# A change to a kernel

A Trainium2 kernel in Tile for eight cores. Each change is traced through the code before it is run; then its result is given, and at the end why.

## The inputs

From the reference program:

~~~python
kernel_name = 'mk_adaln_d2_jaxref_r8_11a483'
~~~

The reference program's inputs, by name, type and shape, before any split over the cores:

~~~text
L0_attn_inputs: bfloat16 [8, 1024, 128]
L0_attn_Wq: bfloat16 [128, 32]
L0_attn_Wk: bfloat16 [128, 32]
L0_attn_Wvdown: bfloat16 [128, 32]
L0_attn_Wvup: bfloat16 [32, 128]
L0_ffn_Wg: bfloat16 [128, 128]
L0_ffn_bg: bfloat16 [128]
L0_ffn_We: bfloat16 [8, 128, 128]
L0_ffn_be: bfloat16 [8, 128]
L0_c: bfloat16 [8, 128]
L0_wmod: bfloat16 [128, 768]
L1_attn_Wq: bfloat16 [128, 128]
L1_attn_Wk: bfloat16 [128, 128]
L1_attn_Wv: bfloat16 [128, 128]
L1_attn_Wout: bfloat16 [128, 128]
L1_attn_bout: bfloat16 [128]
L1_ffn_W1: bfloat16 [8, 512, 128]
L1_ffn_b1: bfloat16 [8, 512]
L1_ffn_W2: bfloat16 [8, 128, 512]
L1_ffn_b2: bfloat16 [8, 128]
L1_c: bfloat16 [8, 128]
L1_wmod: bfloat16 [128, 768]
~~~

## The kernel

This version passes the check below.

~~~python
import numpy as np
import concourse.bass as bass
import concourse.tile as tile
from concourse import mybir
F32 = mybir.dt.float32
BF = mybir.dt.bfloat16
F16 = mybir.dt.float16
U32 = mybir.dt.uint32
ALU = mybir.AluOpType
ACTF = mybir.ActivationFunctionType
AX = mybir.AxisListType
ALL8 = ("core_a", "core_b", "hbm")
NEG = -1e30
EPS = 1e-5
def input_shard_spec():
    return {
        "L0_attn_inputs": (ALL8, None, None),
        "L0_c": (ALL8, None),
        "L1_c": (ALL8, None),
        "L1_ffn_W1": (ALL8, None, None),
        "L1_ffn_b1": (ALL8, None),
        "L1_ffn_W2": (ALL8, None, None),
        "L1_ffn_b2": (ALL8, None),
    }
def _constants():
    ident = np.eye(128, dtype=np.float32)
    cmask = np.where(np.arange(128)[None, :] > np.arange(128)[:, None], NEG, 0.0).astype(np.float32)
    iota8 = np.tile(np.arange(8, dtype=np.float32), (128, 1))
    hm = (np.arange(128)[:, None] // 8 == np.arange(16)[None, :]).astype(np.float32)
    return np.concatenate([ident, cmask, iota8, hm], 1).astype(np.float32)
def kernel(tc, ins, outs):
    nc = tc.nc
    out = outs[0]
    V, S, P, T = nc.vector, nc.scalar, nc.gpsimd, nc.tensor
    consts_np = _constants()
    NC = consts_np.shape[1]
    ctab = nc.inline_tensor(consts_np)
    with (
        tc.sbuf_pool(name="w", bufs=1) as w,
        tc.sbuf_pool(name="big", bufs=1) as big,
        tc.sbuf_pool(name="wk", bufs=4) as wk,
        tc.sbuf_pool(name="pp", bufs=4) as pp,
        tc.psum_pool(name="ps", bufs=1) as ps,
    ):
        mode = {"start": True, "n": 0}
        def mt(dt=F32):
            cols = 512 if dt == F32 else 1024
            if mode["start"]:
                mode["n"] += 1
                if mode["n"] % 4:
                    return ps.tile([128, cols], dt, name="mx", tag="mx", bufs=6, offset=4096)
            return ps.tile([128, cols], dt, name="m", tag="m", bufs=2, offset=0)
        S.preload_act_table_set("natural_log_exp_and_others")
        x = big.tile([128, 8, 128], BF, name="x")
        cst = w.tile([128, NC], F32, name="cst")
        csil = w.tile([128, 2], BF, name="csil")
        wm = [w.tile([128, 768], BF, name=f"wm{i}") for i in range(2)]
        xin = ins["L0_attn_inputs"][0].rearrange("(c p) d -> p c d", p=128)
        nc.sync.dma_start(out=x[:, 0:4, :], in_=xin[:, 0:4, :])
        nc.scalar.dma_start(out=wm[0][:], in_=ins["L0_wmod"][:])
        nc.sync.dma_start(out=csil[:, 0:1], in_=ins["L0_c"][:].rearrange("a p -> p a"))
        nc.scalar.dma_start(out=cst[:], in_=ctab[:])
        nc.sync.dma_start(out=x[:, 4:8, :], in_=xin[:, 4:8, :])
        nc.sync.dma_start(out=csil[:, 1:2], in_=ins["L1_c"][:].rearrange("a p -> p a"))
        wq0 = w.tile([128, 96], BF, name="wq0")
        nc.gpsimd.dma_start(out=wq0[:, 0:32], in_=ins["L0_attn_Wq"][:])
        nc.gpsimd.dma_start(out=wq0[:, 32:64], in_=ins["L0_attn_Wk"][:])
        nc.gpsimd.dma_start(out=wq0[:, 64:96], in_=ins["L0_attn_Wvdown"][:])
        wvup = w.tile([32, 128], BF, name="wvup")
        nc.gpsimd.dma_start(out=wvup[:], in_=ins["L0_attn_Wvup"][:])
        wgb = w.tile([128, 128], BF, name="wgb")
        nc.sync.dma_start(out=wgb[:], in_=ins["L0_ffn_Wg"][:])
        we = w.tile([128, 8, 128], BF, name="we")
        nc.sync.dma_start(out=we[:], in_=ins["L0_ffn_We"][:].rearrange("e d f -> d e f"))
        bgp = w.tile([128, 128], BF, name="bgp")
        bep = w.tile([128, 128], BF, name="bep")
        P.memset(bgp[:], 0.0)
        P.memset(bep[:], 0.0)
        nc.gpsimd.dma_start(out=bgp[0:1, :], in_=ins["L0_ffn_bg"][:].rearrange("(a b) -> a b", a=1))
        nc.gpsimd.dma_start(out=bep[0:8, :], in_=ins["L0_ffn_be"][:])
        wl1 = w.tile([128, 4, 128], BF, name="wl1")
        for n, k in enumerate(("Wq", "Wk", "Wv", "Wout")):
            nc.sync.dma_start(out=wl1[:, n, :], in_=ins["L1_attn_" + k][:])
        nc.sync.dma_start(out=wm[1][:], in_=ins["L1_wmod"][:])
        bout = w.tile([128, 128], BF, name="bout")
        nc.sync.dma_start(out=bout[:], in_=ins["L1_attn_bout"][:].rearrange("(a b) -> a b", a=1).to_broadcast([128, 128]))
        b2b = w.tile([128, 128], BF, name="b2b")
        nc.sync.dma_start(out=b2b[:], in_=ins["L1_ffn_b2"][:].to_broadcast([128, 128]))
        w1 = w.tile([128, 4, 128], BF, name="w1")
        nc.sync.dma_start(out=w1[:], in_=ins["L1_ffn_W1"][0].rearrange("(n p) h -> p n h", p=128))
        w2 = w.tile([128, 512], BF, name="w2")
        nc.sync.dma_start(out=w2[:], in_=ins["L1_ffn_W2"][0])
        b1 = w.tile([128, 4], BF, name="b1")
        nc.sync.dma_start(out=b1[:], in_=ins["L1_ffn_b1"][:].rearrange("a (n p) -> p (a n)", p=128))
        identf = cst[:, 0:128]
        cmf = cst[:, 128:256]
        iota8 = cst[:, 256:264]
        hmf = cst[:, 264:280]
        identb = w.tile([128, 128], BF, name="identb")
        V.tensor_copy(identb[:], identf)
        identh = w.tile([128, 128], F16, name="identh")
        V.tensor_copy(identh[:], identf)
        cmb = w.tile([128, 128], BF, name="cmb")
        V.tensor_copy(cmb[:], cmf)
        onesb = w.tile([128, 128], BF, name="onesb")
        V.memset(onesb[:], 1.0)
        e0 = w.tile([128, 128], BF, name="e0")
        V.memset(e0[:], 0.0)
        V.memset(e0[0:1, :], 1.0)
        epst = w.tile([128, 1], F32, name="epst")
        V.memset(epst[:], EPS)
        mhalf = w.tile([128, 1], F32, name="mhalf")
        V.memset(mhalf[:], -0.5)
        m8p = w.tile([128, 4, 128], BF, name="m8p")
        P.memset(m8p[:], 0.0)
        def ln_stats(src, n, tag, act):
            mv = wk.tile([128, n, 2], F32, name="mv" + tag)
            for c in range(n):
                st = wk.tile([128, 6], F32, name="st" + tag)
                V.bn_stats(st[:], src(c))
                V.bn_aggr(mv[:, c, :], st[:])
            rs = wk.tile([128, n], F32, name="rs" + tag)
            if act:
                S.activation(rs[:], mv[:, :, 1], ACTF.Ln, bias=epst[:])
                S.activation(rs[:], rs[:], ACTF.Exp, scale=-0.5)
            else:
                P.tensor_scalar(rs[:], mv[:, :, 1], EPS, 1.0, op0=ALU.add, op1=ALU.mult)
                P.tensor_tensor(rs[:], rs[:], mhalf[:, 0:1].to_broadcast([128, n]), op=ALU.pow)
            return mv, rs
        sil = w.tile([128, 2], F32, name="sil")
        colm, gate = [], []
        def silu(l):
            sl = slice(l, l + 1)
            S.activation(sil[:, sl], csil[:, sl], ACTF.Exp, scale=-1.0)
            V.tensor_scalar(sil[:, sl], sil[:, sl], 1.0, None, op0=ALU.add)
            V.reciprocal(sil[:, sl], sil[:, sl])
            V.tensor_tensor(sil[:, sl], sil[:, sl], csil[:, sl], op=ALU.mult)
        def modulation(l):
            wmf = w.tile([128, 768], F32, name=f"wmf{l}")
            if l == 0:
                S.copy(wmf[:], wm[l][:])
            else:
                P.tensor_copy(wmf[:], wm[l][:])
            pm = mt()
            for n, k in enumerate((0, 1, 3, 4)):
                T.matmul(pm[:, n:n + 1], lhsT=wmf[:, 128 * k:128 * k + 128], rhs=sil[:, l:l + 1], start=True, stop=True)
            cm = w.tile([128, 4], F32, name=f"colm{l}")
            V.tensor_copy(cm[:, 0:4:2], pm[:, 0:4:2])
            V.tensor_scalar(cm[:, 1:4:2], pm[:, 1:4:2], 1.0, None, op0=ALU.add)
            colm.append(cm)
            silb = w.tile([128, 128], F32, name=f"silb{l}")
            V.tensor_copy(silb[:], sil[:, l:l + 1].to_broadcast([128, 128]))
            pg = mt()
            T.matmul(pg[:, 0:128], lhsT=silb[:], rhs=wmf[:, 256:384], start=True, stop=True)
            T.matmul(pg[:, 128:256], lhsT=silb[:], rhs=wmf[:, 640:768], start=True, stop=True)
            g = w.tile([128, 256], F32, name=f"gate{l}")
            sg = wk.tile([128, 256], F32, name="sg")
            V.tensor_scalar(sg[:], pg[:, 0:256], 0.0, 2.0, op0=ALU.is_ge, op1=ALU.mult)
            V.tensor_scalar(sg[:], sg[:], -1.0, None, op0=ALU.add)
            V.tensor_tensor(g[:], pg[:, 0:256], sg[:], op=ALU.mult)
            V.scalar_tensor_tensor(g[:], g[:], 0.25, sg[:], op0=ALU.max, op1=ALU.mult)
            gate.append(g)
        silu(0)
        modulation(0)
        wq3 = w.tile([128, 96], F32, name="wq3")
        wk3 = w.tile([128, 96], F32, name="wk3")
        P.tensor_copy(wq3[:].rearrange("p (r d) -> p r d", r=3), wq0[:, 0:32].rearrange("p (r d) -> p r d", r=1).to_broadcast([128, 3, 32]))
        P.tensor_copy(wk3[:].rearrange("p (r d) -> p r d", r=3), wq0[:, 32:64].rearrange("p (r d) -> p r d", r=1).to_broadcast([128, 3, 32]))
        pw0 = mt(BF)
        T.transpose(pw0[0:32, 0:128], wq0[:, 64:96], identb[:])
        wvdT = w.tile([32, 128], BF, name="wvdT")
        V.tensor_copy(wvdT[:], pw0[0:32, 0:128])
        pwc = mt()
        T.matmul(pwc[:, 0:128], lhsT=wvdT[:], rhs=wvup[:], start=True, stop=True)
        wc = w.tile([128, 128], F32, name="wc")
        V.tensor_tensor(wc[:], pwc[:, 0:128], gate[0][:, 0:128], op=ALU.mult)
        hT = big.tile([128, 1024], F32, name="hT")
        Qst = big.tile([96, 1024], BF, name="Qst")
        Kst = big.tile([96, 1024], BF, name="Kst")
        Vh = big.tile([128, 8, 128], BF, name="Vh")
        Vl = big.tile([128, 8, 128], BF, name="Vl")
        for half in range(2):
            sl = slice(512 * half, 512 * half + 512)
            mv, rs = ln_stats(lambda c: x[:, 4 * half + c, :], 4, "a", True)
            pt = mt()
            for cc in range(4):
                c = half * 4 + cc
                xn = wk.tile([128, 128], F32, name="xn")
                (V if cc % 2 else P).tensor_scalar(xn[:], x[:, c, :], mv[:, cc, 0:1], rs[:, cc:cc + 1], op0=ALU.subtract, op1=ALU.mult)
                T.transpose(pt[:, 128 * cc:128 * cc + 128], xn[:], identf)
            S.activation(hT[:, sl], pt[:], ACTF.Identity, scale=colm[0][:, 1:2], bias=colm[0][:, 0:1])
            pq = mt()
            T.matmul(pq[0:96, :], lhsT=wq3[:], rhs=hT[:, sl], start=True, stop=True)
            S.copy(Qst[:, sl], pq[0:96, :])
            V.tensor_tensor(Qst[32:64, sl], pq[32:64, :], Qst[32:64, sl], op=ALU.subtract)
            pk = mt()
            T.matmul(pk[0:96, :], lhsT=wk3[:], rhs=hT[:, sl], start=True, stop=True)
            S.copy(Kst[:, sl], pk[0:96, :])
            V.tensor_tensor(Kst[64:96, sl], pk[64:96, :], Kst[64:96, sl], op=ALU.subtract)
            pv = mt()
            for cc in range(4):
                T.matmul(pv[:, 128 * cc:128 * cc + 128], lhsT=hT[:, 512 * half + 128 * cc:512 * half + 128 * cc + 128], rhs=wc[:], start=True, stop=True)
            vhs = Vh[:, 4 * half:4 * half + 4, :].rearrange("p a b -> p (a b)")
            S.copy(vhs, pv[:])
            V.tensor_tensor(Vl[:, 4 * half:4 * half + 4, :].rearrange("p a b -> p (a b)"), pv[:], vhs, op=ALU.subtract)
        U = w.tile([128, 7, 128], F32, name="U")
        Ub = w.tile([128, 7, 128], BF, name="Ub")
        P.tensor_copy(U[:, 6, :], Vh[:, 7, :])
        for i in range(5, -1, -1):
            P.tensor_tensor(U[:, i, :], U[:, i + 1, :], Vh[:, i + 1, :], op=ALU.add)
        P.tensor_copy(Ub[:], U[:])
        vrb = w.tile([128, 7, 128], F32, name="vrb")
        for a, b in ((0, 4), (4, 7)):
            pr = mt()
            T.matmul(pr[:, 0:128 * (b - a)], lhsT=onesb[:], rhs=Ub[:, a:b, :].rearrange("p a b -> p (a b)"), start=True, stop=True)
            S.copy(vrb[:, a:b, :].rearrange("p a b -> p (a b)"), pr[:, 0:128 * (b - a)])
        wgf = w.tile([128, 128], F32, name="wgf")
        P.tensor_copy(wgf[:], wgb[:])
        silu(1)
        modulation(1)
        hm = w.tile([128, 16, 128], BF, name="hm")
        P.tensor_copy(hm[:], hmf.rearrange("p (a b) -> p a b", b=1).to_broadcast([128, 16, 128]))
        wT = w.tile([128, 4, 128], BF, name="wT")
        pw = mt(BF)
        for n in range(4):
            T.transpose(pw[:, 128 * n:128 * n + 128], wl1[:, n, :], identb[:])
        V.tensor_copy(wT[:, 0:3, :], pw[:, 0:384].rearrange("p (a b) -> p a b", a=3))
        V.tensor_tensor(wT[:, 3, :], pw[:, 384:512], gate[1][:, 0:128], op=ALU.mult)
        boutg = w.tile([128, 128], F32, name="boutg")
        P.tensor_tensor(boutg[:], bout[:], gate[1][:, 0:128], op=ALU.mult)
        def ffn_weights():
            pw2 = mt(BF)
            for n in range(4):
                T.transpose(pw2[:, 128 * n:128 * n + 128], w2[:, 128 * n:128 * n + 128], identb[:])
            w2T = w.tile([128, 512], BF, name="w2T")
            V.tensor_copy(w2T[:], pw2[:, 0:512])
            pf = mt()
            for n in range(4):
                T.matmul(pf[:, 0:128], lhsT=w1[:, n, :], rhs=w2T[:, 128 * n:128 * n + 128], start=n == 0, stop=n == 3)
            wf = w.tile([128, 128], BF, name="wf")
            V.tensor_tensor(wf[:], pf[:, 0:128], gate[1][:, 128:256], op=ALU.mult)
            b1b = w.tile([128, 4, 128], BF, name="b1b")
            P.tensor_copy(b1b[:], b1[:].rearrange("p (a b) -> p a b", b=1).to_broadcast([128, 4, 128]))
            pb = mt()
            for n in range(4):
                T.matmul(pb[:, 0:128], lhsT=b1b[:, n, :], rhs=w2T[:, 128 * n:128 * n + 128], start=n == 0, stop=n == 3)
            bff = w.tile([128, 128], F32, name="bff")
            V.tensor_tensor(bff[:], pb[:, 0:128], b2b[:], op=ALU.add)
            P.tensor_tensor(bff[:], bff[:], gate[1][:, 128:256], op=ALU.mult)
            return wf, bff
        SC = float(32 ** -0.5)
        x2 = big.tile([128, 8, 128], F32, name="x2")
        x2b = big.tile([128, 8, 128], F32, name="x2b")
        QT = big.tile([128, 16, 1024], BF, name="QT")
        KT = big.tile([128, 1024], BF, name="KT")
        V1 = big.tile([128, 8, 16, 9], BF, name="V1")
        P.memset(V1[:], 1.0)
        def l0_chunk(i, early):
            def evac(o_, i_):
                if early:
                    S.copy(o_, i_)
                else:
                    V.tensor_copy(o_, i_)
            def evac_mod(o_, i_, sc, bi):
                if early:
                    S.activation(o_, i_, ACTF.Identity, scale=sc, bias=bi)
                else:
                    V.tensor_scalar(o_, i_, sc, bi, op0=ALU.mult, op1=ALU.add)
            qs = slice(128 * i, 128 * i + 128)
            W = 128 * (i + 1)
            S2 = wk.tile([128, 1024], F32, name="S2", bufs=3)
            m = wk.tile([128, 2], F32, name="mx")
            npc = (W + 511) // 512
            for pc in range(npc):
                w0, w1_ = 512 * pc, min(W, 512 * pc + 512)
                n = w1_ - w0
                pS = mt()
                last = pc == npc - 1
                T.matmul(pS[:, 0:n], lhsT=Qst[:, qs], rhs=Kst[:, w0:w1_], start=True, stop=not last)
                if last:
                    T.matmul(pS[:, n - 128:n], lhsT=identb[:], rhs=cmb[:], start=False, stop=True)
                tz = wk.tile([128, 512], BF, name="tz")
                V.tensor_scalar(tz[:, 0:n], pS[:, 0:n], 0.0, NEG, op0=ALU.is_equal, op1=ALU.mult)
                V.tensor_tensor_reduce(S2[:, w0:w1_], in0=pS[:, 0:n], in1=tz[:, 0:n], scale=1.0,
                                       scalar=(-3e38 if pc == 0 else m[:, 0:1]), op0=ALU.add, op1=ALU.max,
                                       accum_out=m[:, pc:pc + 1])
            mx = m[:, npc - 1:npc]
            nm = wk.tile([128, 1], F32, name="nm")
            P.tensor_scalar(nm[:], mx, -SC, 0.0, op0=ALU.mult, op1=ALU.add)
            l = wk.tile([128, 1], F32, name="l")
            Pr = wk.tile([128, 1024], F16, name="Pr", bufs=3)
            S.activation(Pr[:, 0:W], S2[:, 0:W], ACTF.Exp, scale=SC, bias=nm[:], accum_out=l[:])
            f = wk.tile([128, 1], F32, name="f")
            P.tensor_scalar(f[:], mx, -1e29, 1.0, op0=ALU.is_lt, op1=ALU.mult)
            if i < 7:
                l2 = wk.tile([128, 1], F32, name="l2")
                P.tensor_scalar(l2[:], f[:], float(1024 - W), l[:], op0=ALU.mult, op1=ALU.add)
                l = l2
            pt = mt(F16)
            for b in range(i + 1):
                T.transpose(pt[:, 128 * b:128 * b + 128], Pr[:, 128 * b:128 * b + 128], identh[:])
            PT = wk.tile([128, 1024], F16, name="PT", bufs=3)
            evac(PT[:, 0:W], pt[:, 0:W])
            pa = mt()
            for b in range(i + 1):
                T.matmul(pa[:, 0:128], lhsT=PT[:, 128 * b:128 * b + 128], rhs=Vh[:, b, :], start=b == 0, stop=False)
                T.matmul(pa[:, 0:128], lhsT=PT[:, 128 * b:128 * b + 128], rhs=Vl[:, b, :], start=False, stop=b == i)
            rl = wk.tile([128, 1], F32, name="rl")
            V.reciprocal(rl[:], l[:])
            x1 = wk.tile([128, 128], F32, name="x1")
            if i < 7:
                A = wk.tile([128, 128], F32, name="A")
                V.scalar_tensor_tensor(A[:], vrb[:, i, :], f[:], pa[:, 0:128], op0=ALU.mult, op1=ALU.add)
                V.scalar_tensor_tensor(x1[:], A[:], rl[:], x[:, i, :], op0=ALU.mult, op1=ALU.add)
            else:
                V.scalar_tensor_tensor(x1[:], pa[:, 0:128], rl[:], x[:, i, :], op0=ALU.mult, op1=ALU.add)
            mv, rs = ln_stats(lambda c: x1[:], 1, "b", early)
            xn = wk.tile([128, 128], F32, name="xn2")
            P.tensor_scalar(xn[:], x1[:], mv[:, 0, 0:1], rs[:], op0=ALU.subtract, op1=ALU.mult)
            pt = mt()
            T.transpose(pt[:, 0:128], xn[:], identf)
            h2 = wk.tile([128, 128], F32, name="h2")
            evac_mod(h2[:], pt[:, 0:128], colm[0][:, 3:4], colm[0][:, 2:3])
            h2b = wk.tile([128, 128], BF, name="h2b")
            P.tensor_copy(h2b[:], h2[:])
            pl = mt()
            T.matmul(pl[:, 0:128], lhsT=h2[:], rhs=wgf[:], start=True, stop=False)
            T.matmul(pl[:, 0:128], lhsT=e0[:], rhs=bgp[:], start=False, stop=True)
            mx8 = wk.tile([128, 8], F32, name="mx8")
            V.max(mx8[:], pl[:, 0:128])
            ix8 = wk.tile([128, 8], U32, name="ix8")
            V.max_index(ix8[:], mx8[:], pl[:, 0:128])
            ng = wk.tile([128, 1], F32, name="ng")
            P.tensor_scalar(ng[:], mx8[:, 0:1], -1.0, 0.0, op0=ALU.mult, op1=ALU.add)
            je = wk.tile([128, 128], F32, name="je")
            pz = wk.tile([128, 1], F32, name="pz")
            S.activation(je[:], pl[:, 0:128], ACTF.Exp, bias=ng[:], accum_out=pz[:])
            pr_ = wk.tile([128, 1], F32, name="pr_")
            V.reciprocal(pr_[:], pz[:])
            V.tensor_single_scalar(ix8[:, 0:1], ix8[:, 0:1], 7, op=ALU.bitwise_and)
            ixf = wk.tile([128, 1], F32, name="ixf")
            V.tensor_copy(ixf[:], ix8[:, 0:1])
            m8 = wk.tile([128, 8], F32, name="m8")
            V.tensor_scalar(m8[:], iota8, ixf[:], pr_[:], op0=ALU.is_equal, op1=ALU.mult)
            mp = m8p[:, i % 4, :]
            P.tensor_copy(mp[:, 0:8], m8[:])
            pmt = mt(BF)
            T.transpose(pmt[:, 0:128], mp, identb[:])
            m8T = wk.tile([128, 128], BF, name="m8T")
            evac(m8T[:], pmt[:, 0:128])
            gm = wk.tile([128, 8, 128], BF, name="gm")
            for hf in range(2):
                pg = mt()
                T.matmul(pg[:], lhsT=h2b[:], rhs=we[:, 4 * hf:4 * hf + 4, :].rearrange("p a b -> p (a b)"), start=True, stop=True)
                V.tensor_tensor(gm[:, 4 * hf:4 * hf + 4, :], pg[:].rearrange("p (a b) -> p a b", a=4),
                                m8[:, 4 * hf:4 * hf + 4].rearrange("p (a b) -> p a b", b=1).to_broadcast([128, 4, 128]),
                                op=ALU.mult)
            py = mt()
            for e in range(8):
                T.matmul(py[:, 0:128], lhsT=identb[:], rhs=gm[:, e, :], start=e == 0, stop=False)
            T.matmul(py[:, 0:128], lhsT=m8T[:], rhs=bep[:], start=False, stop=True)
            yg = wk.tile([128, 128], F32, name="yg")
            V.scalar_tensor_tensor(yg[:], py[:, 0:128], 0.0, gate[0][:, 128:256], op0=ALU.max, op1=ALU.mult)
            P.tensor_tensor(x2[:, i, :], yg[:], x1[:], op=ALU.add)
            P.tensor_tensor(x2b[:, i, :], x2[:, i, :], boutg[:], op=ALU.add)
            mv, rs = ln_stats(lambda c: x2[:, i, :], 1, "c", early)
            xb = wk.tile([128, 128], BF, name="xb")
            P.tensor_scalar(xb[:], x2[:, i, :], mv[:, 0, 0:1], rs[:], op0=ALU.subtract, op1=ALU.mult)
            ptb = mt(BF)
            T.transpose(ptb[:, 0:128], xb[:], identb[:])
            hb = wk.tile([128, 128], BF, name="hb")
            evac_mod(hb[:], ptb[:, 0:128], colm[1][:, 1:2], colm[1][:, 0:1])
            pqk = mt()
            T.matmul(pqk[:, 0:128], lhsT=wT[:, 0, :], rhs=hb[:], start=True, stop=True)
            T.matmul(pqk[:, 128:256], lhsT=wT[:, 1, :], rhs=hb[:], start=True, stop=True)
            T.matmul(pqk[:, 256:384], lhsT=hb[:], rhs=wT[:, 2, :], start=True, stop=True)
            qb = wk.tile([128, 128], BF, name="qb")
            evac(qb[:], pqk[:, 0:128])
            evac(KT[:, qs], pqk[:, 128:256])
            evac(V1[:, i, :, 0:8], pqk[:, 256:384].rearrange("p (h d) -> p h d", h=16))
            V.tensor_tensor(QT[:, :, qs], qb[:].rearrange("p (a b) -> p a b", a=1).to_broadcast([128, 16, 128]), hm[:], op=ALU.mult)
        for i in range(4):
            l0_chunk(i, True)
        mode["start"] = False
        for i in range(4, 8):
            l0_chunk(i, False)
        wf, bff = ffn_weights()
        SC1 = float(8 ** -0.5)
        mine = big.tile([128, 8, 128], BF, name="mine")
        def exps(pS):
            Pt = pp.tile([128, 1024], BF, name="Pt")
            S.activation(Pt[:], pS[:], ACTF.Exp, scale=SC1)
            return Pt
        def tail(i, acc, co, last):
            a3 = acc[:, co:co + 144].rearrange("p (h d) -> p h d", h=16)
            r16 = wk.tile([128, 16], F32, name="r16")
            V.reciprocal(r16[:], a3[:, :, 8])
            an = wk.tile([128, 16, 8], BF, name="an")
            V.tensor_tensor(an[:], a3[:, :, 0:8], r16[:].rearrange("p (a b) -> p a b", b=1).to_broadcast([128, 16, 8]), op=ALU.mult)
            pt = mt(BF)
            T.transpose(pt[:, 0:128], an[:].rearrange("p a b -> p (a b)"), identb[:])
            aT = wk.tile([128, 128], BF, name="aT")
            V.tensor_copy(aT[:], pt[:, 0:128])
            py = mt()
            T.matmul(py[:, 0:128], lhsT=aT[:], rhs=wT[:, 3, :], start=True, stop=True)
            x3 = wk.tile([128, 128], F32, name="x3")
            V.tensor_tensor(x3[:], py[:, 0:128], x2b[:, i, :], op=ALU.add)
            mv, rs = ln_stats(lambda c: x3[:], 1, "d", last)
            x3b = wk.tile([128, 128], F32, name="x3b")
            P.tensor_tensor(x3b[:], x3[:], bff[:], op=ALU.add)
            xb = wk.tile([128, 128], BF, name="xb2")
            V.tensor_scalar(xb[:], x3[:], mv[:, 0, 0:1], rs[:], op0=ALU.subtract, op1=ALU.mult)
            ptb = mt(BF)
            T.transpose(ptb[:, 0:128], xb[:], identb[:])
            hb = wk.tile([128, 128], BF, name="hb2")
            V.tensor_scalar(hb[:], ptb[:, 0:128], colm[1][:, 3:4], colm[1][:, 2:3], op0=ALU.mult, op1=ALU.add)
            pz_ = mt()
            T.matmul(pz_[:, 0:128], lhsT=hb[:], rhs=wf[:], start=True, stop=True)
            V.tensor_tensor(mine[:, i, :], pz_[:, 0:128], x3b[:], op=ALU.add)
        def gather(c0, c1):
            n = c1 - c0
            ev = big.tile([128, 8, n * 128], BF, name=f"every{c0}")
            mh = mine[:, c0:c1, :].rearrange("p a b -> p (a b)")
            with tc.collective(replica_groups=[list(range(8))], shared_outs=[ev[:]], sems=1) as cc:
                (recv,) = cc.sems
                inc = cc.remote_dma_broadcast_einops(ev[:], mh, remote_sem=recv, repeat="R p f -> S p R f")
                cc.wait_inc(recv, inc, acquire=[ev[:]])
            for c in range(n):
                nc.sync.dma_start(out=out[:, 128 * (c0 + c):128 * (c0 + c) + 128, :].rearrange("r p d -> p r d"),
                                  in_=ev[:, :, 128 * c:128 * c + 128])
        accs = [ps.tile([128, 512], F32, name="acc", tag="acc", bufs=2, offset=12288) for _ in range(2)]
        prev = None
        def pv0(t):
            kc, h0, Pt = t
            for jj in range(2):
                h = h0 + jj
                for qc in range(4):
                    co = (qc % 2) * 144 + 9 * h
                    T.matmul(accs[qc // 2][:, co:co + 9], lhsT=Pt[:, 512 * jj + 128 * qc:512 * jj + 128 * qc + 128],
                             rhs=V1[:, kc, h, :], start=(kc == 0 and h == 0 and qc % 2 == 0), stop=(kc == 7),
                             skip_group_check=True)
        for kc in range(8):
            for h0 in range(0, 16, 2):
                pS = ps.tile([128, 1024], F32, name="pS", tag="S", bufs=2, offset=4096)
                for jj in range(2):
                    T.matmul(pS[:, 512 * jj:512 * jj + 512], lhsT=KT[:, 128 * kc:128 * kc + 128],
                             rhs=QT[:, h0 + jj, 0:512], start=True, stop=True)
                Pt = exps(pS)
                if prev is not None:
                    pv0(prev)
                prev = (kc, h0, Pt)
        pv0(prev)
        for c in range(4):
            tail(c, accs[c // 2], (c % 2) * 144, False)
        gather(0, 4)
        prev = None
        def pv1(t):
            kc, h0, Pt, acc = t
            for jj in range(8):
                h = h0 + jj
                T.matmul(acc[:, 9 * h:9 * h + 9], lhsT=Pt[:, 128 * jj:128 * jj + 128], rhs=V1[:, kc, h, :],
                         start=(kc == 0 and h == 0), stop=(kc == 7), skip_group_check=True)
        for qc in range(4, 8):
            acc = ps.tile([128, 512], F32, name="acc", tag="acc", bufs=2, offset=12288)
            for kc in range(8):
                for h0 in (0, 8):
                    pS = ps.tile([128, 1024], F32, name="pS", tag="S", bufs=2, offset=4096)
                    for jj in range(2):
                        T.matmul(pS[:, 512 * jj:512 * jj + 512], lhsT=KT[:, 128 * kc:128 * kc + 128],
                                 rhs=QT[:, h0 + 4 * jj:h0 + 4 * jj + 4, 128 * qc:128 * qc + 128], start=True, stop=True)
                    Pt = exps(pS)
                    if prev is not None:
                        pv1(prev)
                    prev = (kc, h0, Pt, acc)
            pv1(prev)
            prev = None
            tail(qc, acc, 0, qc == 7)
            gather(qc, qc + 1)
~~~

## The check

Each version is built for the chip and then run in the instruction-level simulator with its race detector on. The run must end, and the outputs must be finite and agree with the reference within bounds. A version can fail by a data race, a semaphore race, a deadlock, NaN or inf, wrong values, a read of memory that it has not written, or a refusal by the build. The simulator fills memory that was never written with NaN and refuses most reads of bytes that still belong to an earlier tile. Tile gives a tile its slot at its first write; tiles of one tag take their slots in the order in which the code first writes them, while other ready work may be reordered; a deadlock over slots is found when the kernel is built.

## Change 1, to the kernel above

~~~diff
--- before.py
+++ after.py
@@ -51,6 +51,13 @@
                     return ps.tile([128, cols], dt, name="mx", tag="mx", bufs=6, offset=4096)
             return ps.tile([128, cols], dt, name="m", tag="m", bufs=2, offset=0)
         S.preload_act_table_set("natural_log_exp_and_others")
+        wz = w.tile([128, 512], BF, name="wz")
+        V.memset(wz[:], 0.0)
+        def warm(n):
+            pz0 = mt()
+            for _ in range(n):
+                T.matmul(pz0[:], lhsT=wz[:, 0:128], rhs=wz[:], start=True, stop=True)
+        warm(11)
         x = big.tile([128, 8, 128], BF, name="x")
         cst = w.tile([128, NC], F32, name="cst")
         csil = w.tile([128, 2], BF, name="csil")
@@ -128,6 +135,7 @@
                 P.tensor_tensor(rs[:], rs[:], mhalf[:, 0:1].to_broadcast([128, n]), op=ALU.pow)
             return mv, rs
         sil = w.tile([128, 2], F32, name="sil")
+        sils = w.tile([128, 2, 2], BF, name="sils")
         colm, gate = [], []
         def silu(l):
             sl = slice(l, l + 1)
@@ -135,24 +143,23 @@
             V.tensor_scalar(sil[:, sl], sil[:, sl], 1.0, None, op0=ALU.add)
             V.reciprocal(sil[:, sl], sil[:, sl])
             V.tensor_tensor(sil[:, sl], sil[:, sl], csil[:, sl], op=ALU.mult)
+            V.tensor_copy(sils[:, l, 0:1], sil[:, sl])
+            V.tensor_tensor(sils[:, l, 1:2], sil[:, sl], sils[:, l, 0:1], op=ALU.subtract)
         def modulation(l):
-            wmf = w.tile([128, 768], F32, name=f"wmf{l}")
-            if l == 0:
-                S.copy(wmf[:], wm[l][:])
-            else:
-                P.tensor_copy(wmf[:], wm[l][:])
             pm = mt()
             for n, k in enumerate((0, 1, 3, 4)):
-                T.matmul(pm[:, n:n + 1], lhsT=wmf[:, 128 * k:128 * k + 128], rhs=sil[:, l:l + 1], start=True, stop=True)
+                for j in range(2):
+                    T.matmul(pm[:, n:n + 1], lhsT=wm[l][:, 128 * k:128 * k + 128], rhs=sils[:, l, j:j + 1], start=j == 0, stop=j == 1)
             cm = w.tile([128, 4], F32, name=f"colm{l}")
             V.tensor_copy(cm[:, 0:4:2], pm[:, 0:4:2])
             V.tensor_scalar(cm[:, 1:4:2], pm[:, 1:4:2], 1.0, None, op0=ALU.add)
             colm.append(cm)
-            silb = w.tile([128, 128], F32, name=f"silb{l}")
-            V.tensor_copy(silb[:], sil[:, l:l + 1].to_broadcast([128, 128]))
+            silb = w.tile([128, 2, 128], BF, name=f"silb{l}")
+            P.tensor_copy(silb[:], sils[:, l, :].rearrange("p (a b) -> p a b", b=1).to_broadcast([128, 2, 128]))
             pg = mt()
-            T.matmul(pg[:, 0:128], lhsT=silb[:], rhs=wmf[:, 256:384], start=True, stop=True)
-            T.matmul(pg[:, 128:256], lhsT=silb[:], rhs=wmf[:, 640:768], start=True, stop=True)
+            for n, k in enumerate((2, 5)):
+                for j in range(2):
+                    T.matmul(pg[:, 128 * n:128 * n + 128], lhsT=silb[:, j, :], rhs=wm[l][:, 128 * k:128 * k + 128], start=j == 0, stop=j == 1)
             g = w.tile([128, 256], F32, name=f"gate{l}")
             sg = wk.tile([128, 256], F32, name="sg")
             V.tensor_scalar(sg[:], pg[:, 0:256], 0.0, 2.0, op0=ALU.is_ge, op1=ALU.mult)
@@ -179,14 +186,14 @@
         Kst = big.tile([96, 1024], BF, name="Kst")
         Vh = big.tile([128, 8, 128], BF, name="Vh")
         Vl = big.tile([128, 8, 128], BF, name="Vl")
-        for half in range(2):
+        def proj_qk(half):
             sl = slice(512 * half, 512 * half + 512)
             mv, rs = ln_stats(lambda c: x[:, 4 * half + c, :], 4, "a", True)
             pt = mt()
             for cc in range(4):
                 c = half * 4 + cc
                 xn = wk.tile([128, 128], F32, name="xn")
-                (V if cc % 2 else P).tensor_scalar(xn[:], x[:, c, :], mv[:, cc, 0:1], rs[:, cc:cc + 1], op0=ALU.subtract, op1=ALU.mult)
+                V.tensor_scalar(xn[:], x[:, c, :], mv[:, cc, 0:1], rs[:, cc:cc + 1], op0=ALU.subtract, op1=ALU.mult)
                 T.transpose(pt[:, 128 * cc:128 * cc + 128], xn[:], identf)
             S.activation(hT[:, sl], pt[:], ACTF.Identity, scale=colm[0][:, 1:2], bias=colm[0][:, 0:1])
             pq = mt()
@@ -197,37 +204,42 @@
             T.matmul(pk[0:96, :], lhsT=wk3[:], rhs=hT[:, sl], start=True, stop=True)
             S.copy(Kst[:, sl], pk[0:96, :])
             V.tensor_tensor(Kst[64:96, sl], pk[64:96, :], Kst[64:96, sl], op=ALU.subtract)
+        def proj_v(half):
             pv = mt()
             for cc in range(4):
                 T.matmul(pv[:, 128 * cc:128 * cc + 128], lhsT=hT[:, 512 * half + 128 * cc:512 * half + 128 * cc + 128], rhs=wc[:], start=True, stop=True)
             vhs = Vh[:, 4 * half:4 * half + 4, :].rearrange("p a b -> p (a b)")
             S.copy(vhs, pv[:])
             V.tensor_tensor(Vl[:, 4 * half:4 * half + 4, :].rearrange("p a b -> p (a b)"), pv[:], vhs, op=ALU.subtract)
-        U = w.tile([128, 7, 128], F32, name="U")
-        Ub = w.tile([128, 7, 128], BF, name="Ub")
-        P.tensor_copy(U[:, 6, :], Vh[:, 7, :])
-        for i in range(5, -1, -1):
-            P.tensor_tensor(U[:, i, :], U[:, i + 1, :], Vh[:, i + 1, :], op=ALU.add)
-        P.tensor_copy(Ub[:], U[:])
         vrb = w.tile([128, 7, 128], F32, name="vrb")
-        for a, b in ((0, 4), (4, 7)):
+        def v_sums():
             pr = mt()
-            T.matmul(pr[:, 0:128 * (b - a)], lhsT=onesb[:], rhs=Ub[:, a:b, :].rearrange("p a b -> p (a b)"), start=True, stop=True)
-            S.copy(vrb[:, a:b, :].rearrange("p a b -> p (a b)"), pr[:, 0:128 * (b - a)])
+            for b in range(1, 8):
+                T.matmul(pr[:, 0:128], lhsT=onesb[:], rhs=Vh[:, b, :], start=b == 1, stop=b == 7)
+            V.tensor_copy(vrb[:, 0, :], pr[:, 0:128])
+            cs = w.tile([128, 7, 128], F32, name="cs")
+            for a, b in ((1, 4), (4, 7)):
+                pr = mt()
+                T.matmul(pr[:, 0:128 * (b - a)], lhsT=onesb[:], rhs=Vh[:, a:b, :].rearrange("p a b -> p (a b)"), start=True, stop=True)
+                S.copy(cs[:, a:b, :].rearrange("p a b -> p (a b)"), pr[:, 0:128 * (b - a)])
+            for i in range(1, 7):
+                P.tensor_tensor(vrb[:, i, :], vrb[:, i - 1, :], cs[:, i, :], op=ALU.subtract)
+        proj_qk(0)
         wgf = w.tile([128, 128], F32, name="wgf")
         P.tensor_copy(wgf[:], wgb[:])
-        silu(1)
-        modulation(1)
         hm = w.tile([128, 16, 128], BF, name="hm")
-        P.tensor_copy(hm[:], hmf.rearrange("p (a b) -> p a b", b=1).to_broadcast([128, 16, 128]))
         wT = w.tile([128, 4, 128], BF, name="wT")
-        pw = mt(BF)
-        for n in range(4):
-            T.transpose(pw[:, 128 * n:128 * n + 128], wl1[:, n, :], identb[:])
-        V.tensor_copy(wT[:, 0:3, :], pw[:, 0:384].rearrange("p (a b) -> p a b", a=3))
-        V.tensor_tensor(wT[:, 3, :], pw[:, 384:512], gate[1][:, 0:128], op=ALU.mult)
         boutg = w.tile([128, 128], F32, name="boutg")
-        P.tensor_tensor(boutg[:], bout[:], gate[1][:, 0:128], op=ALU.mult)
+        def l1_weights():
+            silu(1)
+            modulation(1)
+            P.tensor_copy(hm[:], hmf.rearrange("p (a b) -> p a b", b=1).to_broadcast([128, 16, 128]))
+            pw = mt(BF)
+            for n in range(4):
+                T.transpose(pw[:, 128 * n:128 * n + 128], wl1[:, n, :], identb[:])
+            V.tensor_copy(wT[:, 0:3, :], pw[:, 0:384].rearrange("p (a b) -> p a b", a=3))
+            V.tensor_tensor(wT[:, 3, :], pw[:, 384:512], gate[1][:, 0:128], op=ALU.mult)
+            P.tensor_tensor(boutg[:], bout[:], gate[1][:, 0:128], op=ALU.mult)
         def ffn_weights():
             pw2 = mt(BF)
             for n in range(4):
@@ -284,9 +296,10 @@
                 V.tensor_tensor_reduce(S2[:, w0:w1_], in0=pS[:, 0:n], in1=tz[:, 0:n], scale=1.0,
                                        scalar=(-3e38 if pc == 0 else m[:, 0:1]), op0=ALU.add, op1=ALU.max,
                                        accum_out=m[:, pc:pc + 1])
+            yield
             mx = m[:, npc - 1:npc]
             nm = wk.tile([128, 1], F32, name="nm")
-            P.tensor_scalar(nm[:], mx, -SC, 0.0, op0=ALU.mult, op1=ALU.add)
+            V.tensor_scalar(nm[:], mx, -SC, 0.0, op0=ALU.mult, op1=ALU.add)
             l = wk.tile([128, 1], F32, name="l")
             Pr = wk.tile([128, 1024], F16, name="Pr", bufs=3)
             S.activation(Pr[:, 0:W], S2[:, 0:W], ACTF.Exp, scale=SC, bias=nm[:], accum_out=l[:])
@@ -296,11 +309,13 @@
                 l2 = wk.tile([128, 1], F32, name="l2")
                 P.tensor_scalar(l2[:], f[:], float(1024 - W), l[:], op0=ALU.mult, op1=ALU.add)
                 l = l2
+            yield
             pt = mt(F16)
             for b in range(i + 1):
                 T.transpose(pt[:, 128 * b:128 * b + 128], Pr[:, 128 * b:128 * b + 128], identh[:])
             PT = wk.tile([128, 1024], F16, name="PT", bufs=3)
             evac(PT[:, 0:W], pt[:, 0:W])
+            yield
             pa = mt()
             for b in range(i + 1):
                 T.matmul(pa[:, 0:128], lhsT=PT[:, 128 * b:128 * b + 128], rhs=Vh[:, b, :], start=b == 0, stop=False)
@@ -314,15 +329,17 @@
                 V.scalar_tensor_tensor(x1[:], A[:], rl[:], x[:, i, :], op0=ALU.mult, op1=ALU.add)
             else:
                 V.scalar_tensor_tensor(x1[:], pa[:, 0:128], rl[:], x[:, i, :], op0=ALU.mult, op1=ALU.add)
+            yield
             mv, rs = ln_stats(lambda c: x1[:], 1, "b", early)
             xn = wk.tile([128, 128], F32, name="xn2")
-            P.tensor_scalar(xn[:], x1[:], mv[:, 0, 0:1], rs[:], op0=ALU.subtract, op1=ALU.mult)
+            V.tensor_scalar(xn[:], x1[:], mv[:, 0, 0:1], rs[:], op0=ALU.subtract, op1=ALU.mult)
             pt = mt()
             T.transpose(pt[:, 0:128], xn[:], identf)
             h2 = wk.tile([128, 128], F32, name="h2")
             evac_mod(h2[:], pt[:, 0:128], colm[0][:, 3:4], colm[0][:, 2:3])
             h2b = wk.tile([128, 128], BF, name="h2b")
             P.tensor_copy(h2b[:], h2[:])
+            yield
             pl = mt()
             T.matmul(pl[:, 0:128], lhsT=h2[:], rhs=wgf[:], start=True, stop=False)
             T.matmul(pl[:, 0:128], lhsT=e0[:], rhs=bgp[:], start=False, stop=True)
@@ -331,7 +348,7 @@
             ix8 = wk.tile([128, 8], U32, name="ix8")
             V.max_index(ix8[:], mx8[:], pl[:, 0:128])
             ng = wk.tile([128, 1], F32, name="ng")
-            P.tensor_scalar(ng[:], mx8[:, 0:1], -1.0, 0.0, op0=ALU.mult, op1=ALU.add)
+            V.tensor_scalar(ng[:], mx8[:, 0:1], -1.0, 0.0, op0=ALU.mult, op1=ALU.add)
             je = wk.tile([128, 128], F32, name="je")
             pz = wk.tile([128, 1], F32, name="pz")
             S.activation(je[:], pl[:, 0:128], ACTF.Exp, bias=ng[:], accum_out=pz[:])
@@ -342,6 +359,7 @@
             V.tensor_copy(ixf[:], ix8[:, 0:1])
             m8 = wk.tile([128, 8], F32, name="m8")
             V.tensor_scalar(m8[:], iota8, ixf[:], pr_[:], op0=ALU.is_equal, op1=ALU.mult)
+            yield
             mp = m8p[:, i % 4, :]
             P.tensor_copy(mp[:, 0:8], m8[:])
             pmt = mt(BF)
@@ -355,21 +373,24 @@
                 V.tensor_tensor(gm[:, 4 * hf:4 * hf + 4, :], pg[:].rearrange("p (a b) -> p a b", a=4),
                                 m8[:, 4 * hf:4 * hf + 4].rearrange("p (a b) -> p a b", b=1).to_broadcast([128, 4, 128]),
                                 op=ALU.mult)
+            yield
             py = mt()
             for e in range(8):
                 T.matmul(py[:, 0:128], lhsT=identb[:], rhs=gm[:, e, :], start=e == 0, stop=False)
             T.matmul(py[:, 0:128], lhsT=m8T[:], rhs=bep[:], start=False, stop=True)
             yg = wk.tile([128, 128], F32, name="yg")
             V.scalar_tensor_tensor(yg[:], py[:, 0:128], 0.0, gate[0][:, 128:256], op0=ALU.max, op1=ALU.mult)
-            P.tensor_tensor(x2[:, i, :], yg[:], x1[:], op=ALU.add)
+            V.tensor_tensor(x2[:, i, :], yg[:], x1[:], op=ALU.add)
             P.tensor_tensor(x2b[:, i, :], x2[:, i, :], boutg[:], op=ALU.add)
+            yield
             mv, rs = ln_stats(lambda c: x2[:, i, :], 1, "c", early)
             xb = wk.tile([128, 128], BF, name="xb")
-            P.tensor_scalar(xb[:], x2[:, i, :], mv[:, 0, 0:1], rs[:], op0=ALU.subtract, op1=ALU.mult)
+            V.tensor_scalar(xb[:], x2[:, i, :], mv[:, 0, 0:1], rs[:], op0=ALU.subtract, op1=ALU.mult)
             ptb = mt(BF)
             T.transpose(ptb[:, 0:128], xb[:], identb[:])
             hb = wk.tile([128, 128], BF, name="hb")
             evac_mod(hb[:], ptb[:, 0:128], colm[1][:, 1:2], colm[1][:, 0:1])
+            yield
             pqk = mt()
             T.matmul(pqk[:, 0:128], lhsT=wT[:, 0, :], rhs=hb[:], start=True, stop=True)
             T.matmul(pqk[:, 128:256], lhsT=wT[:, 1, :], rhs=hb[:], start=True, stop=True)
@@ -378,13 +399,9 @@
             evac(qb[:], pqk[:, 0:128])
             evac(KT[:, qs], pqk[:, 128:256])
             evac(V1[:, i, :, 0:8], pqk[:, 256:384].rearrange("p (h d) -> p h d", h=16))
-            V.tensor_tensor(QT[:, :, qs], qb[:].rearrange("p (a b) -> p a b", a=1).to_broadcast([128, 16, 128]), hm[:], op=ALU.mult)
-        for i in range(4):
-            l0_chunk(i, True)
-        mode["start"] = False
-        for i in range(4, 8):
-            l0_chunk(i, False)
-        wf, bff = ffn_weights()
+            for eng, h0 in ((V, 0), (P, 10)):
+                h1 = 10 if h0 == 0 else 16
+                eng.tensor_tensor(QT[:, h0:h1, qs], qb[:].rearrange("p (a b) -> p a b", a=1).to_broadcast([128, h1 - h0, 128]), hm[:, h0:h1, :], op=ALU.mult)
         SC1 = float(8 ** -0.5)
         mine = big.tile([128, 8, 128], BF, name="mine")
         def exps(pS):
@@ -428,51 +445,85 @@
             for c in range(n):
                 nc.sync.dma_start(out=out[:, 128 * (c0 + c):128 * (c0 + c) + 128, :].rearrange("r p d -> p r d"),
                                   in_=ev[:, :, 128 * c:128 * c + 128])
-        accs = [ps.tile([128, 512], F32, name="acc", tag="acc", bufs=2, offset=12288) for _ in range(2)]
-        prev = None
-        def pv0(t):
-            kc, h0, Pt = t
-            for jj in range(2):
-                h = h0 + jj
-                for qc in range(4):
-                    co = (qc % 2) * 144 + 9 * h
-                    T.matmul(accs[qc // 2][:, co:co + 9], lhsT=Pt[:, 512 * jj + 128 * qc:512 * jj + 128 * qc + 128],
-                             rhs=V1[:, kc, h, :], start=(kc == 0 and h == 0 and qc % 2 == 0), stop=(kc == 7),
-                             skip_group_check=True)
-        for kc in range(8):
-            for h0 in range(0, 16, 2):
-                pS = ps.tile([128, 1024], F32, name="pS", tag="S", bufs=2, offset=4096)
-                for jj in range(2):
-                    T.matmul(pS[:, 512 * jj:512 * jj + 512], lhsT=KT[:, 128 * kc:128 * kc + 128],
-                             rhs=QT[:, h0 + jj, 0:512], start=True, stop=True)
-                Pt = exps(pS)
-                if prev is not None:
-                    pv0(prev)
-                prev = (kc, h0, Pt)
-        pv0(prev)
-        for c in range(4):
-            tail(c, accs[c // 2], (c % 2) * 144, False)
-        gather(0, 4)
-        prev = None
-        def pv1(t):
-            kc, h0, Pt, acc = t
+        accs = {}
+        pend = []
+        done = {}
+        def pv(t):
+            qc, kc, h0, Pt = t
+            acc, co, first = accs[qc]
             for jj in range(8):
                 h = h0 + jj
-                T.matmul(acc[:, 9 * h:9 * h + 9], lhsT=Pt[:, 128 * jj:128 * jj + 128], rhs=V1[:, kc, h, :],
-                         start=(kc == 0 and h == 0), stop=(kc == 7), skip_group_check=True)
-        for qc in range(4, 8):
+                st = accs["fresh"].pop(id(acc), False)
+                T.matmul(acc[:, co + 9 * h:co + 9 * h + 9], lhsT=Pt[:, 128 * jj:128 * jj + 128], rhs=V1[:, kc, h, :],
+                         start=st, stop=done[qc] == 15 and jj == 7, skip_group_check=True)
+            done[qc] += 1
+            if done[qc] == 16:
+                finish_chunk(qc)
+        accs["fresh"] = {}
+        def finish_chunk(qc):
+            tail(qc, accs[qc][0], accs[qc][1], qc == 7)
+            if qc in (2, 5):
+                gather(qc - 2, qc + 1)
+            elif qc > 5:
+                gather(qc, qc + 1)
+        def open_acc(qcs):
             acc = ps.tile([128, 512], F32, name="acc", tag="acc", bufs=2, offset=12288)
-            for kc in range(8):
-                for h0 in (0, 8):
-                    pS = ps.tile([128, 1024], F32, name="pS", tag="S", bufs=2, offset=4096)
-                    for jj in range(2):
-                        T.matmul(pS[:, 512 * jj:512 * jj + 512], lhsT=KT[:, 128 * kc:128 * kc + 128],
-                                 rhs=QT[:, h0 + 4 * jj:h0 + 4 * jj + 4, 128 * qc:128 * qc + 128], start=True, stop=True)
-                    Pt = exps(pS)
-                    if prev is not None:
-                        pv1(prev)
-                    prev = (kc, h0, Pt, acc)
-            pv1(prev)
-            prev = None
-            tail(qc, acc, 0, qc == 7)
-            gather(qc, qc + 1)
+            accs["fresh"][id(acc)] = True
+            for n, qc in enumerate(qcs):
+                accs[qc] = (acc, 144 * n, n == 0)
+                done[qc] = 0
+        def unit(u):
+            qc, kc, h0 = u
+            pS = ps.tile([128, 1024], F32, name="pS", tag="S", bufs=2, offset=4096)
+            for jj in range(2):
+                T.matmul(pS[:, 512 * jj:512 * jj + 512], lhsT=KT[:, 128 * kc:128 * kc + 128],
+                         rhs=QT[:, h0 + 4 * jj:h0 + 4 * jj + 4, 128 * qc:128 * qc + 128], start=True, stop=True)
+            Pt = exps(pS)
+            pend.append((qc, kc, h0, Pt))
+            if len(pend) > 2:
+                pv(pend.pop(0))
+        queue = []
+        def arrive(t):
+            if t < 6:
+                pairs = [(q, t) for q in range(t)] + [(t, k) for k in range(t + 1)]
+            elif t == 7:
+                pairs = [(q, k) for q in range(6) for k in (6, 7)]
+                pairs += [(q, k) for q in (6, 7) for k in range(8)]
+            else:
+                pairs = []
+            queue.extend((q, k, h0) for q, k in pairs for h0 in (0, 8))
+        def drain(n):
+            while n and queue:
+                u = queue.pop(0)
+                if u == (0, 0, 0):
+                    open_acc((0, 1, 2))
+                if u[0] == 3 and 3 not in accs:
+                    open_acc((3, 4, 5))
+                if u[0] in (6, 7) and u[0] not in accs:
+                    open_acc((u[0],))
+                unit(u)
+                n -= 1
+        gens = {i: l0_chunk(i, i < 3) for i in range(8)}
+        NST, D = 10, 3
+        for step in range(D * 7 + NST):
+            for i in range(8):
+                if 0 <= step - D * i < NST:
+                    next(gens[i], None)
+                    if step - D * i == NST - 1:
+                        arrive(i)
+            if step == 0:
+                proj_qk(1)
+            elif step == 1:
+                proj_v(0)
+                proj_v(1)
+                v_sums()
+            elif step == 3:
+                l1_weights()
+            elif step == NST - 1:
+                mode["start"] = False
+            if step >= NST - 1:
+                drain(3)
+        wf, bff = ffn_weights()
+        drain(10 ** 6)
+        while pend:
+            pv(pend.pop(0))
~~~

### Trace

1. Hunks in order.
 - `wz`, `warm(11)`: new bf16 tile and one unread PSUM tile from `mt()`.
 - `sils`: bf16 high and low parts of `sil`. `modulation` drops `wmf` and multiplies `wm[l]` by both parts; `silb` becomes [128,2,128] bf16.
 - The half loop becomes `proj_qk`/`proj_v`. `U`/`Ub` go, and `v_sums` with `cs` builds `vrb`.
 - `l1_weights` becomes a function.
 - `l0_chunk` becomes a generator with yields; several P operations move to V; the `QT` write is split between V and P.
 - The two attention loops become `queue`, `unit`, `pv`, `open_acc`, `finish_chunk` and a step loop. Tags "S", "acc", "m", "mx" and `pp`; gathers (0,3), (3,6), (6,7), (7,8).

2. `warm`: `V.memset(wz[:], 0.0)` precedes the matmuls. `pz0` is fp32 [128,512], one bank, and all eleven writes are on TensorE, where PSUM writes land in issue order. Nothing reads it. Closed.

3. `sils`: `silu` writes column j=0 as the bf16 rounding, then j=1 as the remainder. Are both written before `modulation(l)`? Yes: `silu(0)` precedes `modulation(0)`, and `l1_weights` calls both for l=1. In `pm`, each column runs start on j=0, then j=1. The start clears has_written over the whole bank, as the Trainium skill's PSUM page states, but it clears bits, not data, and each earlier column is already complete. `pg` also finishes n=0 before n=1. The product keeps about 16 bits of `sil`, and `wm` was bf16 already. Closed.

4. `v_sums`: `vrb[:,0]` is the sum of Vh 1..7. `cs` is filled for 1..3 and 4..6; index 0 is neither written nor read. `vrb[i] = vrb[i-1] - cs[i]` gives vrb[1] = sum of 2..7 and vrb[6] = Vh 7. The old code had U[6] = Vh 7 and U[0] = sum of 1..7, so the values match. The P instructions touch SBUF only. Closed.

5. Yield count: after the scores, after `l2`, after `PT`, after `x1`, after `h2b`, after `m8`, after `gm`, after `x2b`, after `hb`: nine yields, ten stages, and `NST` is 10. Chunk i runs at steps 3i to 3i+9; chunk 7 ends at step 30, and `range(31)` ends there.

6. First reads in the new order. Chunk 0 stage 0 at step 0 needs Qst/Kst columns 0:128; `proj_qk(0)` ran earlier. `Vh`, `Vl` and `vrb` come at step 1, first read by a chunk in stage 3 at step 3. `boutg` is written at step 3, read at step 7; `colm[1]` at step 8; `wT` and `hm` at step 9. Chunk 4 starts at step 12 and needs `proj_qk(1)` from step 0. Closed by the step loop.

7. `wk` slots with interleaved chunks: at most stages 9, 6, 3 and 0 coexist, four chunks. The longest-lived tile is `x1`, stages 3 to 7, overlapping two chunks; bufs is 4. `S2` (0 to 1), `Pr` (1 to 2) and `PT` (2 to 3) have bufs 3 and are not shared within three steps. `m8p[:, i % 4]` repeats after twelve steps. PSUM tiles never cross a yield. Closed.

8. Queue coverage. For t<6 there are 2t+1 pairs, 36 in all, 72 units. For q<6, k from 0 to 5 each appears once, then `(q, 6)` and `(q, 7)` at t=7: eight k, sixteen units. q=6 and q=7 get eight k each. `done[qc] == 16` is reached exactly once. A unit (q,k) enters only after both chunks have run stage 9, which writes QT, KT and V1.

9. Could `tail` run before `wf, bff` exist? Arrivals are at steps 9, 12, 15, 18, 21, 24 and 30. Draining takes 2 at step 9, 6 over steps 12 and 13, and 48 over steps 15 to 30: 56 of 72. The t=7 units wait behind the remaining 16, so no chunk completes before `ffn_weights()`. Closed.

10. `pv` start flag: `accs["fresh"].pop(id(acc), False)` is True once per tile. Tile objects stay referenced by `accs`, so ids do not repeat. The first matmul clears the bank; later columns up to 3*144=432 overwrite where clear and add where set. Stop comes only on the final matmul of each chunk; the Trainium skill's PSUM page states that `last_mm` has no observable effect, and `skip_group_check=True` remains. Values close.

11. A bank is now shared by three chunks: `tail(0)` reads columns 0:144 on V while `pv` of chunk 1 writes columns 144.. on TensorE. Is this a collision? The accesses are in one tile, and Tile serialises any same-bank pair of two engines within a tensor. No start falls between them. Closed.

12. Acc slots: the tiles are (0,1,2), (3,4,5), 6, 7. The t=7 list finishes 0 to 5 before (6,0,0), and `pv` is FIFO, so tails 0 to 2 are issued before the first write of tile 6, and tails 3 to 5 before tile 7. No cycle. `pend` holds at most three; `pp` has four.

13. "mx" covers banks 2 to 7, "S" 2 to 5, "acc" 6 and 7. `mode["start"] = False` comes at step 9 before the first `drain(3)`, so every mx tile precedes S and acc in program order. The first pv comes only at step 12, since step 9 gives two units and `len(pend) > 2` fails. The old acc write needed QT of chunks 0 to 3; the new one needs only chunk 0's. Could acc take bank 6 before a step-9 mx tile is written, and hold it to the end? Slots come from a free pool, and banks 2 to 5 are returned after each S exponential, so the mx tile can still proceed. How the allocator chooses among overlapping offsets is not printed; some risk stays.

14. Gathers: `gather(0, 3)` runs after tail 2, with 0 and 1 finished before it; (3,6) likewise. Names every0, every3, every6 and every7 are distinct and total 6+6+2+2 = 16 KiB, as before. Removing `wmf`, `U` and `Ub` outweighs `wz` and `cs`, so space shrinks.

15. `QT`: V writes heads 0:10 and P writes 10:16, disjoint, all operands in SBUF. The operations moved to V read SBUF with fp32 pointer scalars. Legal.

16. Forecast: no fault was found. The riskiest new access is the early `acc` write in banks 6 and 7 next to late mx tiles and to V reads of the same bank. It is closed by `elif step == NST - 1: mode["start"] = False`, ahead of every drain, and by the same-bank ordering. A slot deadlock is the remaining risk; the version is expected to pass.

Verdict before the run: it passes the check (chance of passing: 77 in 100).

### Result

The version passed the check.

## Why change 1 passed

A near version read memory that it had not written, or went out of bounds:

~~~text
concourse.bass_interp.WorkerFailure: Worker process crashed during simulation: 2 (exit code 1), 3 (exit code 1), 4 (exit code 1), 5 (exit code 1), 6 (exit code 1), 7 (exit code 1), 8 (exit code 1)
Worker 2 raised RuntimeError: Attempt to read data for sbuf tensor mine_285 (id: 67) accessed memory that's partially uninitialized
(The other workers' errors are in this exception's `raised`, and on stderr.)
~~~

From that version to this one:

~~~diff
--- before.py
+++ after.py
@@ -498,5 +498,5 @@
                 if u == (0, 0, 0):
                     open_acc((0, 1, 2))
-                if u == (3, 3, 0) or (u[0] == 3 and 3 not in accs):
+                if u[0] == 3 and 3 not in accs:
                     open_acc((3, 4, 5))
                 if u[0] in (6, 7) and u[0] not in accs:
~~~

The near version breaks the bookkeeping of `open_acc`, which sets `done[qc] = 0` and points `accs[qc]` at a fresh tile for each chunk of a group. `tail` runs only at `done[qc] == 16`, so a group must open exactly once. For chunks 3 to 5 the line that ensures this is `if u[0] == 3 and 3 not in accs:`.

`arrive(3)` queues (3,0), (3,1), (3,2), (3,3) in that order, so (3,0,0) opens the group. The near version's `u == (3, 3, 0) or` opens it again. Six units of chunk 3 have passed by then; `pend` keeps two, so four have been through `pv`. Their counts and sums are dropped. Only 12 of the 16 remain, so `done[3]` never reaches 16 and `tail(3, ...)` never writes `mine[:, 3, :]`. No attention unit of chunks 4 and 5 had been issued by then, so both still finish; `finish_chunk(5)` then calls `gather(3, 6)`, which sends `mine[:, 3:6]`. That fits the message: `mine_285`, "partially uninitialized". The message names no chunk, so index 3 comes from the code. The deciding rule, one opening per group, also comes from the code; the checker's rule on unwritten reads exposed the breach.

The trace in hindsight. The forecast was right. Steps 8, 10 and 12 decided it: sixteen units per chunk, `done[qc] == 16` met once, and four accumulator tiles. No step that the forecast turned on was found false. Step 15 said too much: of the operations moved from P to V, only those that write `xn` and `xb` take pointer scalars; `nm` and `ng` take immediates, `x2` is a `tensor_tensor`, and the copy into `vrb[:, 0, :]`, moved from S, reads PSUM. VectorE may do all of these, so its conclusion stands. The recount agrees: 36 pairs and 72 units before t=7, 56 drained by step 30, 16 left ahead of the t=7 units.

Step 8 took for granted that no count is reset. Step 10 checked the start flag per tile, and step 12 listed the groups, but no step closed the reopening of a group on `3 not in accs`; that risk was covered only in part.

Step 13 rested on an allocator choice that is not printed. The pass settles that this build found no slot deadlock and no checked fault there; it settles nothing about the chip.

To carry over. Where a work queue opens accumulators on demand and a completion count triggers the write that a later gather sends, trace the arrival order and check that the opening condition holds exactly once per group, since a second opening resets the count and drops partial sums.
